# A change to a kernel

A Trainium2 kernel in Tile for eight cores. Each change is traced through the code before it is run; then its result is given, and at the end why.

## The inputs

From the reference program:

~~~python
kernel_name = 'mk_xattn_seq_d2_seqx_r8_c1c2a3'
~~~

The reference program's inputs, by name, type and shape, before any split over the cores:

~~~text
x: bfloat16 [128, 64, 160]
ctx_2048: bfloat16 [128, 64, 256]
L0_xattn_Wq: bfloat16 [160, 160]
L0_xattn_Wk: bfloat16 [160, 256]
L0_xattn_Wv: bfloat16 [160, 256]
L0_xattn_Wk_ip: bfloat16 [160, 256]
L0_xattn_Wv_ip: bfloat16 [160, 256]
L0_xattn_Wo: bfloat16 [160, 160]
L0_xattn_bo: bfloat16 [160]
L1_xattn_a1_wq: bfloat16 [160, 1280]
L1_xattn_a1_wk: bfloat16 [160, 1280]
L1_xattn_a1_wv: bfloat16 [160, 1280]
L1_xattn_a1_wo: bfloat16 [1280, 160]
L1_xattn_a1_bo: bfloat16 [160]
L1_xattn_a2_wq: bfloat16 [160, 1280]
L1_xattn_a2_wk: bfloat16 [256, 1280]
L1_xattn_a2_wv: bfloat16 [256, 1280]
L1_xattn_a2_wo: bfloat16 [1280, 160]
L1_xattn_a2_bo: bfloat16 [160]
L1_xattn_ff_w1: bfloat16 [160, 1280]
L1_xattn_ff_b1: bfloat16 [1280]
L1_xattn_ff_w2: bfloat16 [640, 160]
L1_xattn_ff_b2: bfloat16 [160]
L1_xattn_ln1_g: bfloat16 [160]
L1_xattn_ln1_b: bfloat16 [160]
L1_xattn_ln2_g: bfloat16 [160]
L1_xattn_ln2_b: bfloat16 [160]
L1_xattn_ln3_g: bfloat16 [160]
L1_xattn_ln3_b: bfloat16 [160]
~~~

## The kernel

This version passes the check below.

~~~python
import ml_dtypes
import numpy as np
from concourse import bass, mybir
BF = mybir.dt.bfloat16
F32 = mybir.dt.float32
I32 = mybir.dt.int32
AF = mybir.ActivationFunctionType
ALU = mybir.AluOpType
NT = 8
G = 2
TPG = NT // G
GT = TPG * 128
SHIFT = 28.0
VH = ((0, 8), (8, 16), (16, 20))
def input_shard_spec():
    return {
        "x": (("core_a", "core_b", "hbm"), None, None),
        "ctx_2048": (("core_a", "core_b", "hbm"), None, None),
    }
def kernel(tc, ins, outs):
    nc = tc.nc
    out = outs[0]
    W = {k.replace("L1_xattn_", ""): v for k, v in ins.items()}
    pools = [
        tc.tile_pool(name="const", bufs=1),
        tc.tile_pool(name="work", bufs=2),
        tc.tile_pool(name="pt", bufs=3),
        tc.tile_pool(name="small", bufs=4),
        tc.tile_pool(name="vp", bufs=3),
        tc.tile_pool(name="qk", bufs=5),
        tc.tile_pool(name="t2k", bufs=7),
        tc.tile_pool(name="psum", bufs=8, space=bass.MemoryType.PSUM),
    ]
    const, work, ptp, small, vp, qk, t2k, psum = [p.__enter__() for p in pools]
    load = {"act": 0.0, "dve": 0.0}
    def ps_f32():
        return psum.tile([128, 512], F32, tag="ps", name="ps")
    def ps_bf():
        return psum.tile([128, 1024], BF, tag="ps", name="ps")
    def ca(n):
        load["act"] += n * 0.833 + 60
    def cd(n, r=1.0):
        load["dve"] += n * 1.042 / r + 68
    def evac(o, i, n, bf=False):
        a = load["act"] + n * 0.833 + 60
        d = load["dve"] + n * 1.042 / (2 if bf else 1) + 68
        if a <= d:
            nc.scalar.copy(o, i)
            load["act"] = a
        else:
            nc.vector.tensor_copy(out=o, in_=i)
            load["dve"] = d
    ident_d = nc.inline_tensor(np.eye(128, dtype=ml_dtypes.bfloat16), name="ident_c")
    mk = np.zeros((128, 6), np.float32)
    for p in range(128):
        mk[p, (p % 32) // 8] = 1.0
        for v in range(2):
            mk[p, 4 + v] = float((p % 32) // 8 == 2 * ((p // 32) % 2) + v)
    mask_d = nc.inline_tensor(mk, name="mask_c")
    nc.scalar.preload_act_table_set("natural_log_exp_and_others")
    ident = const.tile([128, 128], BF, name="ident")
    mask = const.tile([128, 6], F32, name="mask")
    xf = W["x"][:].rearrange("b s c -> (b s) c").rearrange("(p t) c -> t p c", t=128)
    cf = W["ctx_2048"][:].rearrange("b s c -> (b s) c").rearrange("(p t) c -> t p c", t=128)
    w0 = {}
    cin = [t2k.tile([128, TPG, 256], BF, name="cin", tag="t2k") for g in range(G)]
    xin = [const.tile([128, TPG, 160], BF, name=f"xin{g}") for g in range(G)]
    for nm, kk in (("Wk", 256), ("Wq", 160), ("Wv", 256), ("Wo", 160)):
        w0[nm] = work.tile([128, 2, 256], BF, name="raw" + nm, tag="gt", bufs=4)
    nc.sync.dma_start(out=ident[:], in_=ident_d[:])
    nc.sync.dma_start(out=cin[0][:], in_=cf[:, 0:TPG])
    for nm in ("Wk", "Wq", "Wv", "Wo"):
        nc.scalar.dma_start(out=w0[nm][0:80, :, 0 : W["L0_xattn_" + nm].shape[1]], in_=W["L0_xattn_" + nm][:].rearrange("(k p) c -> p k c", p=80))
    nc.sync.dma_start(out=xin[0][:], in_=xf[:, 0:TPG])
    nc.sync.dma_start(out=mask[:], in_=mask_d[:])
    nc.sync.dma_start(out=cin[1][:], in_=cf[:, TPG:NT])
    nc.sync.dma_start(out=xin[1][:], in_=xf[:, TPG:NT])
    vec = const.tile([16, 256], BF, name="vec")
    nc.vector.memset(vec[:].bitcast(F32), 0.0)
    def bcast_row(nm):
        t = const.tile([128, 160], BF, name="bc_" + nm)
        nc.gpsimd.dma_start(t[:], W[nm][:].unsqueeze(0).broadcast_to([128, 160]))
        return t
    b_o0 = bcast_row("L0_xattn_bo")
    def load_w160(nm, n):
        t = const.tile([128, n], BF, name="w_" + nm)
        nc.sync.dma_start(out=t[:], in_=W[nm][0:128, :])
        if nm == "a1_wv":
            u = const.tile([128, 512], BF, name="wt_" + nm)
            for r, (h0, h1) in enumerate(VH):
                nc.sync.dma_start(out=u[32 * r : 32 * r + 32, 0 : (h1 - h0) * 64], in_=W[nm][128:160, h0 * 64 : h1 * 64])
            return t, u
        u = const.tile([128, 3, 128], BF, name="wt_" + nm)
        for r in range(4):
            nc.sync.dma_start(out=u[32 * r : 32 * r + 32, 0 : (13 - r) // 4, :],
                              in_=W[nm][128:160, :].rearrange("p (c n) -> p c n", n=128)[:, r:10:4, :])
        return t, u
    def load_w256(nm, n):
        t = const.tile([128, 2, n], BF, name="w_" + nm)
        nc.sync.dma_start(out=t[:], in_=W[nm][:].rearrange("(k p) n -> p k n", p=128))
        return t
    def load_wo(nm):
        t = const.tile([128, 10, 160], BF, name="w_" + nm)
        nc.sync.dma_start(out=t[:], in_=W[nm][:].rearrange("(k p) n -> p k n", p=128))
        return t
    for i, nm in enumerate(("ln1_g", "ln1_b", "ln2_g", "ln2_b", "ln3_g", "ln3_b")):
        nc.gpsimd.dma_start(vec[i : i + 1, 0:160], W[nm][:].unsqueeze(0))
        nc.gpsimd.dma_start(
            vec[i : i + 1, 160:256].rearrange("o (r c) -> o r c", r=3),
            W[nm][128:160].unsqueeze(0).unsqueeze(0).broadcast_to([1, 3, 32]),
        )
    nc.gpsimd.dma_start(vec[6:16, 0:128], W["ff_b1"][:].rearrange("(r c) -> r c", r=10))
    wk2 = load_w256("a2_wk", 1280)
    wv2 = load_w256("a2_wv", 1280)
    wq1 = load_w160("a1_wq", 1280)
    wk1 = load_w160("a1_wk", 1280)
    wv1 = load_w160("a1_wv", 1280)
    b_a1 = bcast_row("a1_bo")
    b_a2 = bcast_row("a2_bo")
    b_f2 = bcast_row("ff_b2")
    wo1 = load_wo("a1_wo")
    wq2 = load_w160("a2_wq", 1280)
    wo2 = load_wo("a2_wo")
    wf1 = load_w160("ff_w1", 1280)
    wf2 = const.tile([128, 5, 160], BF, name="wf2")
    nc.sync.dma_start(out=wf2[:], in_=W["ff_w2"][:].rearrange("(k p) n -> p k n", p=128))
    v0blk = const.tile([128, NT * 2, 10, 18], BF, name="v0blk")
    nc.vector.memset(v0blk[:].bitcast(F32), 0.0)
    nc.vector.memset(v0blk[0:64, :, :, 8:9], 1.0)
    nc.vector.memset(v0blk[64:128, :, :, 17:18], 1.0)
    NPT = 6
    ptb = [const.tile([128, 8, 128], BF, name=f"ptb{i}") for i in range(NPT)]
    for t in ptb:
        nc.gpsimd.memset(t[:].bitcast(F32), 0.0)
    ptn = [0]
    vcol = const.tile([128, 32], F32, name="vcol")
    def wT(nm, nk):
        t = const.tile([128, nk, 256], BF, name="T" + nm)
        raw = w0[nm]
        width = W["L0_xattn_" + nm].shape[1]
        ps = ps_bf()
        for k in range(nk):
            kw = min(128, width - 128 * k)
            for b in range(2):
                nc.tensor.transpose(ps[0:kw, k * 256 + 80 * b : k * 256 + 80 * b + 80], raw[0:80, b, 128 * k : 128 * k + kw], ident[0:80, 0:80])
        for k in range(nk):
            kw = min(128, width - 128 * k)
            if kw < 128:
                nc.vector.memset(t[:, k, :].bitcast(F32), 0.0)
            nc.vector.tensor_copy(out=t[0:kw, k, 0:160], in_=ps[0:kw, k * 256 : k * 256 + 160])
            nc.vector.tensor_copy(
                out=t[0:kw, k, 160:256].rearrange("p (r c) -> p r c", r=3),
                in_=ps[0:kw, k * 256 + 128 : k * 256 + 160].unsqueeze(1).broadcast_to([kw, 3, 32]),
            )
        return t
    xres = const.tile([128, NT, 160], F32, name="xres")
    rzall = const.tile([128, 3, NT, 20], F32, name="rzall")
    y = xin
    perm = const.tile([128, 2, 192], BF, name="perm")
    nc.gpsimd.memset(perm[:].bitcast(F32), 0.0)
    for sh in range(2):
        nc.gpsimd.tensor_copy(out=perm[:, sh, 64:128], in_=ident[:, sh:128:2])
    ctxT = [const.tile([128, 2, GT], BF, name=f"ctxT{g}") for g in range(G)]
    T0 = {}
    st = [dict() for _ in range(G)]
    def ln_a(g, li, bias, pr, newton=False):
        d = st[g]
        if pr == 0:
            d[("nh", li)] = t2k.tile([128, TPG, 256], BF, name="nh", tag="t2k")
            if li == 3:
                d["xb"] = t2k.tile([128, TPG, 256], BF, name="xb", tag="t2k")
        nh = d[("nh", li)]
        mv = small.tile([128, 2, 2], F32, name="mv")
        for k in range(2):
            sx = small.tile([128, 6], F32, name="st")
            nc.vector.bn_stats(out=sx[:], in_=xres[:, g * TPG + 2 * pr + k, :])
            nc.vector.bn_aggr(out=mv[:, k, :], in_=sx[:])
            cd(160)
            cd(10)
        rstd = small.tile([128, 2], F32, name="rstd")
        if newton:
            ve = small.tile([128, 2], F32, name="ve")
            ta = small.tile([128, 2], F32, name="ta")
            nc.vector.tensor_scalar(out=ve[:], in0=mv[:, :, 1], scalar1=1e-5, scalar2=None, op0=ALU.add)
            nc.vector.tensor_scalar(out=ta[:].bitcast(I32), in0=ve[:].bitcast(I32), scalar1=1, scalar2=None, op0=ALU.logical_shift_right)
            nc.vector.tensor_scalar(out=rstd[:].bitcast(I32), in0=ta[:].bitcast(I32), scalar1=-1, scalar2=0x5F3759DF, op0=ALU.mult, op1=ALU.add)
            for _ in range(3):
                nc.vector.tensor_tensor(out=ta[:], in0=rstd[:], in1=rstd[:], op=ALU.mult)
                nc.vector.scalar_tensor_tensor(out=ta[:], in0=ta[:], scalar=-0.5, in1=ve[:], op0=ALU.mult, op1=ALU.mult)
                nc.vector.scalar_tensor_tensor(out=rstd[:], in0=ta[:], scalar=1.5, in1=rstd[:], op0=ALU.add, op1=ALU.mult)
            cd(700)
        else:
            lnv = small.tile([128, 2], F32, name="lnv")
            nc.scalar.activation(lnv[:], mv[:, :, 1], AF.Ln, bias=1e-5)
            nc.scalar.activation(rstd[:], lnv[:], AF.Exp, scale=-0.5)
            ca(200)
        for k in range(2):
            i = 2 * pr + k
            xt = xres[:, g * TPG + i, :]
            kw = dict(scalar1=mv[:, k, 0:1], scalar2=rstd[:, k : k + 1], op0=ALU.subtract, op1=ALU.mult)
            nc.vector.tensor_scalar(out=nh[:, i, 0:128], in0=xt[:, 0:128], **kw)
            nc.vector.tensor_scalar(out=nh[:, i, 128:256].rearrange("p (r c) -> p r c", r=4),
                                    in0=xt[:, 128:160].unsqueeze(1).broadcast_to([128, 4, 32]), **kw)
            cd(250)
            cd(60)
        for k in range(2):
            p = g * TPG + 2 * pr + k
            nc.gpsimd.tensor_tensor(out=d["xb"][:, 2 * pr + k, 0:160] if li == 3 else xres[:, p, :], in0=xres[:, p, :], in1=bias[:], op=ALU.add)
    def ln_b(g, li, t0=0, t1=TPG):
        nh = st[g][("nh", li)]
        ps = [ps_bf(), ps_bf()]
        n = (t1 - t0) * 128
        for k in range(2):
            for i in range(t0, t1):
                o = (i - t0) * 128
                nc.tensor.transpose(ps[k][:, o : o + 128], nh[:, i, 128 * k : 128 * k + 128], ident[:])
        if t0 == 0:
            st[g]["nT"] = [work.tile([128, GT], BF, name=f"nT{k}", bufs=3) for k in range(2)]
        nT = st[g]["nT"]
        c = 2 * (li - 1)
        ts = slice(128 * t0, 128 * t1)
        nc.vector.tensor_scalar(out=nT[0][:, ts], in0=ps[0][:, 0:n], scalar1=vcol[:, c : c + 1], scalar2=vcol[:, c + 1 : c + 2],
                                op0=ALU.mult, op1=ALU.add)
        nc.scalar.activation(nT[1][:, ts], ps[1][:, 0:n], AF.Identity, scale=vcol[:, 16 + c : 17 + c], bias=vcol[:, 17 + c : 18 + c])
        cd(n, 2)
        ca(n + 200)
    def unit160(items):
        banks = [ps_f32() for _ in items]
        for b, (lhs, rhs, lt, rt, w) in enumerate(items):
            nc.tensor.matmul(banks[b][:, 0:w], lt, rt, start=True, stop=False)
        for b, (lhs, rhs, lt, rt, w) in enumerate(items):
            nc.tensor.matmul(banks[b][:, 0:w], lhs, rhs, start=False, stop=True)
        return banks
    def tail_item(g, wt, c, ts=slice(0, GT)):
        w, u = wt
        nT = st[g]["nT"]
        r = slice(32 * (c % 4), 32 * (c % 4) + 32)
        return (w[:, c * 128 : c * 128 + 128], nT[0][:, ts], u[r, c // 4, :], nT[1][r, ts], ts.stop - ts.start)
    def projT_unit(g, chunks):
        chunks = sorted(chunks, key=lambda z: z[2] % 4)
        banks = unit160([tail_item(g, wt, c) for _, wt, c in chunks])
        for (dst, _, c), ps in zip(chunks, banks):
            evac(dst[:, c, :], ps[:], 512)
    def projV_unit(g, V, wv, i):
        nT = st[g]["nT"]
        w, u = wv
        ts = slice(128 * i, 128 * i + 128)
        items = []
        for r, (h0, h1) in enumerate(VH):
            n = (h1 - h0) * 64
            rs = slice(32 * r, 32 * r + 32)
            items.append((nT[0][:, ts], w[:, h0 * 64 : h1 * 64], nT[1][rs, ts], u[rs, 0:n], n))
        for (h0, h1), ps in zip(VH, unit160(items)):
            evac_v(V, i, h0, h1, ps)
    def evac_v(V, i, h0, h1, ps):
        n = (h1 - h0) * 64
        evac(V[:, i, h0:h1, 0:64], ps[:, 0:n].rearrange("p (h d) -> p h d", d=64), n)
    def new_v():
        V = vp.tile([128, TPG, 20, 65], BF, name="V", tag="V")
        nc.gpsimd.memset(V[:, :, :, 64:65], 1.0)
        return V
    def new_qk():
        return qk.tile([128, 10, GT], BF, name="QK", tag="qk")
    def seg_qkv1(g):
        d = st[g]
        def first():
            d["Q"], d["K"], d["V"] = new_qk(), new_qk(), new_v()
        units = [[("Q", c) for c in range(0, 4)], [("K", c) for c in range(0, 4)], [("Q", c) for c in range(4, 8)],
                 [("K", c) for c in range(4, 8)], [("Q", 8), ("Q", 9), ("K", 8), ("K", 9)]]
        segs = []
        for u, cs in enumerate(units):
            def f(u=u, cs=cs):
                if u == 0:
                    first()
                if u == 4:
                    for n in ("Q", "K"):
                        projT_unit(g, [(d[n], wq1 if n == "Q" else wk1, c) for n2, c in cs if n2 == n])
                else:
                    projT_unit(g, [(d[n], wq1 if n == "Q" else wk1, c) for n, c in cs])
            segs.append(f)
        for i in range(TPG):
            segs.append(lambda i=i: projV_unit(g, d["V"], wv1, i))
        return segs
    def seg_q2(g):
        d = st[g]
        segs = []
        for cs in (range(0, 4), range(4, 8), range(8, 10)):
            def f(cs=cs):
                if cs[0] == 0:
                    d["Q2"] = new_qk()
                projT_unit(g, [(d["Q2"], wq2, c) for c in cs])
            segs.append(f)
        return segs
    def seg_kv2(g):
        d = st[g]
        segs = []
        for c in range(0, 10, 2):
            def f(c=c):
                if c == 0:
                    d["K2"], d["V2"] = new_qk(), new_v()
                for cc in (c, c + 1):
                    ps = ps_f32()
                    for k in range(2):
                        nc.tensor.matmul(ps[:], wk2[:, k, cc * 128 : cc * 128 + 128], ctxT[g][:, k, :], start=(k == 0), stop=(k == 1))
                    evac(d["K2"][:, cc, :], ps[:], 512)
            segs.append(f)
        for i in range(TPG):
            def f(i=i):
                for h0, h1 in VH:
                    ps = ps_f32()
                    n = (h1 - h0) * 64
                    for k in range(2):
                        nc.tensor.matmul(ps[:, 0:n], ctxT[g][:, k, 128 * i : 128 * i + 128], wv2[:, k, h0 * 64 : h1 * 64],
                                         start=(k == 0), stop=(k == 1))
                    evac_v(d["V2"], i, h0, h1, ps)
            segs.append(f)
        return segs
    def seg_attn(g, Qn, Kn, Vn, wo, li, bias, by_dma):
        d = st[g]
        pj = [(i, j) for i in range(TPG) for j in range(10)]
        loc = {}
        def S(u):
            ps = [ps_f32(), ps_f32()]
            pt = ptb[ptn[0] % NPT]
            ptn[0] += 1
            for s, (i, j) in enumerate(pj[4 * u : 4 * u + 4]):
                for hp in range(2):
                    r = slice(64 * hp, 64 * hp + 64)
                    nc.tensor.matmul(ps[hp][:, 128 * s : 128 * s + 128], d[Kn][r, j, 128 * i : 128 * i + 128],
                                     d[Qn][r, j, 128 * i : 128 * i + 128], start=True, stop=True)
                    loc[(i, 2 * j + hp)] = (pt, 4 * hp + s)
            for hp in range(2):
                v = ps[hp][:].rearrange("p (s q) -> p s q", q=128)
                for bp in range(2):
                    r = slice(64 * bp, 64 * bp + 64)
                    nc.scalar.activation(pt[r, 4 * hp : 4 * hp + 4, r], v[r, :, r], AF.Exp, bias=-SHIFT, scale=0.125)
                    ca(256)
        def PV(i):
            on = work.tile([128, 20, 64], BF, name="On")
            d[("on", i)] = on
            for h0, h1 in ((0, 7), (7, 14), (14, 20)):
                n = h1 - h0
                po = ps_f32()
                for h in range(h0, h1):
                    pt, sl = loc[(i, h)]
                    nc.tensor.matmul(po[:, (h - h0) * 65 : (h - h0) * 65 + 65], pt[:, sl, :], d[Vn][:, i, h, :], start=True, stop=True)
                pov = po[:, 0 : n * 65].rearrange("p (j d) -> p j d", d=65)
                rz = rzall[:, li - 1, g * TPG + i, h0:h1]
                nc.vector.reciprocal(out=rz, in_=pov[:, :, 64])
                nc.vector.tensor_tensor(out=on[:, h0:h1, :], in0=pov[:, :, 0:64], in1=rz.unsqueeze(2).broadcast_to([128, n, 64]), op=ALU.mult)
                cd(n * 64)
                cd(40)
        def T(i):
            on = d[("on", i)]
            OT = work.tile([128, 10, 128], BF, name="OT", bufs=3)
            d[("OT", i)] = OT
            if by_dma:
                nc.sync.dma_start_transpose(out=OT[:], in_=on[:].rearrange("p h d -> p (h d)"))
                return
            for b in range(2):
                ps = ps_bf()
                for j in range(5):
                    nc.tensor.transpose(ps[:, j * 128 : j * 128 + 128], on[:, 2 * (5 * b + j) : 2 * (5 * b + j) + 2, :].rearrange("p j d -> p (j d)"), ident[:])
                evac(OT[:, 5 * b : 5 * b + 5, :], ps[:, 0:640].rearrange("p (j q) -> p j q", q=128), 640, True)
        def WO(i):
            p = g * TPG + i
            pw = ps_f32()
            for j in range(10):
                nc.tensor.matmul(pw[:, 0:160], d[("OT", i)][:, j, :], wo[:, j, :], start=(j == 0), stop=(j == 9))
            nc.vector.tensor_tensor(out=xres[:, p, :], in0=pw[:, 0:160], in1=xres[:, p, :], op=ALU.add)
            cd(160)
            if i % 2 == 1:
                ln_a(g, li, bias, i // 2, newton=(li == 3 and g == 1))
        return [
            lambda: (S(0), S(1)), lambda: (S(2), S(3)), lambda: (PV(0), T(0) if by_dma else None),
            lambda: (S(4), S(5)), lambda: (PV(1), T(1) if by_dma else T(0)),
            lambda: (S(6), S(7)), lambda: (WO(0), PV(2), T(2) if by_dma else T(1)),
            lambda: (S(8), S(9)), lambda: (WO(1), PV(3), T(3) if by_dma else T(2)),
            lambda: (WO(2), None if by_dma else T(3)), lambda: WO(3),
        ]
    def seg_l0(g):
        d = st[g]
        p0 = g * TPG
        def a0():
            xr = t2k.tile([128, TPG, 256], BF, name="xr", tag="t2k")
            nc.vector.tensor_copy(out=xr[:, :, 0:160], in_=xin[g][:])
            for r in range(3):
                nc.vector.tensor_copy(out=xr[:, :, 160 + 32 * r : 192 + 32 * r], in_=xin[g][:, :, 128:160])
            for i in range(TPG):
                nc.gpsimd.tensor_tensor(out=xres[:, p0 + i, :], in0=xin[g][:, i, :], in1=b_o0[:], op=ALU.add)
            ps = ps_bf()
            for k in range(2):
                for i in range(TPG):
                    nc.tensor.transpose(ps[:, k * 512 + i * 128 : k * 512 + i * 128 + 128], cin[g][:, i, 128 * k : 128 * k + 128], ident[:])
            evac(ctxT[g][:], ps[:].rearrange("p (k t) -> p k t", k=2), 1024, True)
            ps = ps_bf()
            for k in range(2):
                for i in range(TPG):
                    nc.tensor.transpose(ps[:, k * 512 + i * 128 : k * 512 + i * 128 + 128], xr[:, i, 128 * k : 128 * k + 128], ident[:])
            xT = t2k.tile([128, 2, GT], BF, name="xT", tag="t2k")
            evac(xT[:], ps[:].rearrange("p (k t) -> p k t", k=2), 1024, True)
            d["xT"] = xT
        def kq(which):
            w, src = (T0["Wk"], ctxT[g]) if which == "k0" else (T0["Wq"], d["xT"])
            dst = t2k.tile([128, 2, GT], BF, name=which, tag="t2k")
            for c in range(2):
                ps = ps_f32()
                for k in range(2):
                    nc.tensor.matmul(ps[:], w[:, k, c * 128 : c * 128 + 128], src[:, k, :], start=(k == 0), stop=(k == 1))
                evac(dst[:, c, :], ps[:], 512)
            d[which] = dst
            if which == "k0":
                km = work.tile([128, 2 * TPG, 4, 64], BF, name="km", tag="km", bufs=2)
                km1 = work.tile([128, TPG, 2, 64], BF, name="km1", bufs=2)
                for v in range(4):
                    nc.vector.tensor_scalar(out=km[:, :, v, :], in0=dst[:, 0, :].rearrange("p (b k) -> p b k", k=64),
                                            scalar1=mask[:, v : v + 1], scalar2=None, op0=ALU.mult)
                    cd(200)
                for bp in range(2):
                    r = slice(64 * bp, 64 * bp + 64)
                    for v in range(2):
                        nc.vector.tensor_scalar(out=km1[r, :, v, :], in0=dst[r, 1, :].rearrange("p (i b k) -> p i b k", b=2, k=64)[:, :, bp, :],
                                                scalar1=mask[r, 4 + v : 5 + v], scalar2=None, op0=ALU.mult)
                        cd(100)
                d["km"], d["km1"] = km, km1
        def v0():
            for bb in range(2):
                ps = ps_f32()
                for b4 in range(4):
                    b = 4 * bb + b4
                    for hp in range(2):
                        for k in range(2):
                            nc.tensor.matmul(ps[64 * hp : 64 * hp + 64, b4 * 80 : b4 * 80 + 80],
                                             ctxT[g][:, k, b * 64 : b * 64 + 64],
                                             T0["Wv"][:, k, 0:160].rearrange("p (j h d) -> p h j d", h=2, d=8)[:, hp],
                                             start=(k == 0), stop=(k == 1))
                for hp in range(2):
                    evac(v0blk[64 * hp : 64 * hp + 64, g * 2 * TPG + 4 * bb : g * 2 * TPG + 4 * bb + 4, :, 9 * hp : 9 * hp + 8].rearrange("p b j d -> p (b j) d"),
                         ps[64 * hp : 64 * hp + 64, 0:320].rearrange("p (bj d) -> p bj d", d=8), 320)
        def s0(i, half):
            km, km1, q0 = d["km"], d["km1"], d["q0"]
            pts = d.setdefault(("pts", i), {})
            ps = [ps_f32(), ps_f32()]
            pt = ptp.tile([128, 2, 320], BF, name="pt")
            for s in range(5):
                for bk in range(2):
                    rg = 2 * half + bk
                    r = slice(32 * rg, 32 * rg + 32)
                    if s < 4:
                        bp, v = s // 2, s % 2
                        jj, c = 2 * rg + v, 0
                        lt = km[r, 2 * i + bp, 2 * v : 2 * v + 2, :]
                    else:
                        bp, jj, c = half, 8 + bk, 1
                        lt = km1[r, i, :, :]
                    t0 = i * 128 + bp * 64
                    nc.tensor.matmul(ps[bk][:, s * 64 : s * 64 + 64], lt.rearrange("p v k -> p (v k)"), q0[r, c, t0 : t0 + 64], start=True, stop=True)
                    pts[(bp, jj)] = pt[:, bk, s * 64 : s * 64 + 64]
            for bk in range(2):
                nc.scalar.activation(pt[:, bk, :], ps[bk][:, 0:320], AF.Exp, scale=float(1.0 / np.sqrt(8.0)))
                ca(320)
        def pv0(i0):
            if i0 == 0:
                d["on0"] = t2k.tile([128, TPG, 256], BF, name="on0", tag="t2k")
                nc.gpsimd.memset(d["on0"][:, :, 160:256], 0.0)
            for i in (i0, i0 + 1):
                po = ps_f32()
                for (bp, jj), sl in sorted(d[("pts", i)].items(), key=lambda z: (z[0][1], z[0][0])):
                    nc.tensor.matmul(po[64 * bp : 64 * bp + 64, jj * 18 : jj * 18 + 18],
                                     sl, v0blk[:, 2 * (p0 + i) + bp, jj, :], start=True, stop=True)
                pov = po[:, 0:180].rearrange("p (h d) -> p h d", d=9)
                rz = rzall[:, 0, p0 + i, :]
                nc.vector.reciprocal(out=rz, in_=pov[:, :, 8])
                cd(120)
                nc.vector.tensor_tensor(out=d["on0"][:, i, 0:160].rearrange("p (h d) -> p h d", d=8), in0=pov[:, :, 0:8],
                                        in1=rz.unsqueeze(2).broadcast_to([128, 20, 8]), op=ALU.mult)
                cd(160)
        def t0():
            on = d["on0"]
            ps = ps_bf()
            for k in range(2):
                for i in range(TPG):
                    nc.tensor.transpose(ps[:, k * 512 + i * 128 : k * 512 + i * 128 + 128], on[:, i, 128 * k : 128 * k + 128], ident[:])
            oT = t2k.tile([128, 2, GT], BF, name="oT", tag="t2k")
            evac(oT[:], ps[:].rearrange("p (k t) -> p k t", k=2), 1024, True)
            d["oT"] = oT
        def wo0():
            for pr in range(2):
                pw = ps_f32()
                for i in range(2):
                    t = 2 * pr + i
                    for k in range(2):
                        nc.tensor.matmul(pw[:, i * 160 : i * 160 + 160], d["oT"][:, k, t * 128 : t * 128 + 128],
                                         T0["Wo"][:, k, 0:160], start=(k == 0), stop=(k == 1))
                nc.vector.tensor_tensor(out=xres[:, p0 + 2 * pr : p0 + 2 * pr + 2, :], in0=pw[:, 0:320].rearrange("p (i c) -> p i c", c=160),
                                        in1=xres[:, p0 + 2 * pr : p0 + 2 * pr + 2, :], op=ALU.add)
                cd(320)
            for pr in range(2):
                ln_a(g, 1, b_a1, pr)
        segs = [a0, lambda: kq("k0"), lambda: kq("q0"), v0]
        for i in range(TPG):
            for half in range(2):
                segs.append(lambda i=i, half=half: s0(i, half))
                if i == 2 and half == 0:
                    segs.append(lambda: pv0(0))
        segs += [lambda: pv0(2), t0, wo0]
        return segs
    def seg_ff(g, t0, t1):
        d = st[g]
        ts = slice(128 * t0, 128 * t1)
        n = 128 * (t1 - t0)
        def f1(cs):
            order = sorted([(c + 5, 0) for c in cs] + [(c, 1) for c in cs], key=lambda z: z[0] % 4)
            banks = dict(zip(order, unit160([tail_item(g, wf1, c, ts) for c, _ in order])))
            for c in cs:
                gt = work.tile([128, GT], BF, name="gt", bufs=4)
                nc.scalar.activation(gt[:, 0:n], banks[(c + 5, 0)][:, 0:n], AF.Gelu, bias=vcol[:, 11 + c : 12 + c])
                ca(n + 140)
                nc.vector.scalar_tensor_tensor(out=d["aT"][:, c, ts], in0=banks[(c, 1)][:, 0:n], scalar=vcol[:, 6 + c : 7 + c], in1=gt[:, 0:n],
                                               op0=ALU.add, op1=ALU.mult)
                cd(n + 60)
        def f2(pr):
            pw = ps_f32()
            p = g * TPG + 2 * pr
            for sh in range(2):
                o = pw[:, sh * 160 : sh * 160 + 160]
                for t in range(2):
                    nc.tensor.matmul(o, perm[:, sh, 64 - 64 * t : 192 - 64 * t], d["xb"][:, 2 * pr + t, 0:160], start=(t == 0), stop=False)
                for c in range(5):
                    nc.tensor.matmul(o, d["aT"][:, c, 256 * pr + sh : 256 * pr + 256 : 2], wf2[:, c, :], start=False, stop=(c == 4))
            evac(y[g][:, 2 * pr : 2 * pr + 2, :], pw[:, 0:320].rearrange("p (i c) -> p i c", c=160), 320)
            cd(320)
            send(g, pr)
        def first():
            if t0 == 0:
                d["aT"] = work.tile([128, 5, GT], BF, name="aT", tag="km", bufs=2)
            f1((0, 2))
        return [first, lambda: f1((1, 3)), lambda: f1((4,))] + [lambda pr=pr: f2(pr) for pr in range(t0 // 2, t1 // 2)]
    def mix(a, b):
        out = []
        run([lambda f=f: out.append(f) for f in a], [lambda f=f: out.append(f) for f in b])
        return out
    def run(a, b=()):
        a, b = list(a), list(b)
        n, m = len(a), len(b)
        ib = 0
        for k, f in enumerate(a):
            f()
            while ib < m and (ib + 1) * n <= (k + 1) * m:
                b[ib]()
                ib += 1
        for f in b[ib:]:
            f()
    of = out[:].rearrange("b s c -> (b s) c").rearrange("(r q p s) c -> p q r (s c)", r=8, q=4, s=2)
    cc = None
    ev = {}
    def send(g, pr):
        k = 2 * g + pr
        cc.remote_dma_broadcast_einops(ev[k][:], y[g][:, 2 * pr : 2 * pr + 2, :].rearrange("p a b -> p (a b)"), remote_sem=cc.sems[k],
                                       repeat="R p f -> S p R f")
    def store(k):
        cc.wait_inc(cc.sems[k], 16, acquire=[ev[k][:]])
        for h in range(2):
            nc.sync.dma_start(out=of[:, k, 4 * h : 4 * h + 4], in_=ev[k][:, 4 * h : 4 * h + 4])
    with tc.manual_schedule(engines={mybir.EngineType.PE}):
        for nm in ("Wk", "Wq", "Wv", "Wo"):
            T0[nm] = wT(nm, 2)
        la, lb = seg_l0(0), seg_l0(1)
        k2a, k2b = seg_kv2(0), seg_kv2(1)
        qa, qb = seg_qkv1(0), seg_qkv1(1)
        run(la[0:4])
        run(la[4:], mix(lb[0:7], k2a[0:5]))
        pv = ps_bf()
        nc.tensor.transpose(pv[:, 0:16], vec[:, 0:128], ident[0:16, 0:16])
        nc.tensor.transpose(pv[:, 16:32], vec[:, 128:256], ident[0:16, 0:16])
        nc.vector.tensor_copy(out=vcol[:], in_=pv[:, 0:32])
        run(lb[7:10], k2a[5:9])
        ln_b(0, 1)
        run(lb[10:], qa[0:5])
        a1a, a1b = [seg_attn(g, "Q", "K", "V", wo1, 2, b_a2, True) for g in range(G)]
        run(qa[5:])
        run(a1a[0:2])
        ln_b(1, 1)
        run(a1a[2:9], qb)
        run([a1b[0], a1b[1], a1a[9], a1b[2], a1b[3], a1a[10]], k2b[0:2])
        run(a1b[4:9], [k2b[2], lambda: ln_b(0, 2)] + seg_q2(0))
        a2a, a2b = [seg_attn(g, "Q2", "K2", "V2", wo2, 3, b_f2, g == 0) for g in range(G)]
        run([a2a[0], a2a[1], k2b[3], a1b[9], a2a[2], a2a[3], a1b[10]], k2b[4:6])
        run(a2a[4:9], k2b[6:9] + [lambda: ln_b(1, 2)])
        et = [qk.tile([128, 2, 8, 320], BF, name="ev", tag="qk") for g in range(G)]
        for k in range(4):
            ev[k] = et[k // 2][:, k % 2]
        with tc.collective(replica_groups=[list(range(8))], shared_outs=[e[:] for e in et], sems=4) as cc:
            fa, fb0, fb1 = seg_ff(0, 0, 4), seg_ff(1, 0, 2), seg_ff(1, 2, 4)
            with tc.manual_schedule(engines={mybir.EngineType.PE, mybir.EngineType.Activation}):
                q2b = seg_q2(1)
                run([q2b[0], q2b[1], a2a[9], a2b[0], q2b[2], a2b[1], a2a[10], a2b[2], a2b[3], a2b[4], a2b[5]])
                ln_b(0, 3)
                run([a2b[7], a2b[6], fa[0], a2b[8]])
                run(fa[1:])
                store(0)
                store(1)
                ln_b(1, 3, 0, 2)
                run([a2b[9], fb0[0], a2b[10]])
                run(fb0[1:])
                ln_b(1, 3, 2, 4)
                store(2)
                run(fb1)
                store(3)
    for p in reversed(pools):
        p.__exit__(None, None, None)
~~~

## The check

Each version is built for the chip and then run in the instruction-level simulator with its race detector on. The run must end, and the outputs must be finite and agree with the reference within bounds. A version can fail by a data race, a semaphore race, a deadlock, NaN or inf, wrong values, a read of memory that it has not written, or a refusal by the build. The simulator fills memory that was never written with NaN and refuses most reads of bytes that still belong to an earlier tile. Tile gives a tile its slot at its first write; tiles of one tag take their slots in the order in which the code first writes them, while other ready work may be reordered; a deadlock over slots is found when the kernel is built.

## Change 1, to the kernel above

~~~diff
--- before.py
+++ after.py
@@ -24,14 +24,13 @@
     pools = [
         tc.tile_pool(name="const", bufs=1),
         tc.tile_pool(name="work", bufs=2),
-        tc.tile_pool(name="pt", bufs=3),
         tc.tile_pool(name="small", bufs=4),
         tc.tile_pool(name="vp", bufs=3),
         tc.tile_pool(name="qk", bufs=5),
         tc.tile_pool(name="t2k", bufs=7),
         tc.tile_pool(name="psum", bufs=8, space=bass.MemoryType.PSUM),
     ]
-    const, work, ptp, small, vp, qk, t2k, psum = [p.__enter__() for p in pools]
+    const, work, small, vp, qk, t2k, psum = [p.__enter__() for p in pools]
     load = {"act": 0.0, "dve": 0.0}
     def ps_f32():
         return psum.tile([128, 512], F32, tag="ps", name="ps")
@@ -336,7 +335,7 @@
                     nc.scalar.activation(pt[r, 4 * hp : 4 * hp + 4, r], v[r, :, r], AF.Exp, bias=-SHIFT, scale=0.125)
                     ca(256)
         def PV(i):
-            on = work.tile([128, 20, 64], BF, name="On")
+            on = work.tile([128, 20, 64], BF, name="On", tag="oo", bufs=6)
             d[("on", i)] = on
             for h0, h1 in ((0, 7), (7, 14), (14, 20)):
                 n = h1 - h0
@@ -352,7 +351,7 @@
                 cd(40)
         def T(i):
             on = d[("on", i)]
-            OT = work.tile([128, 10, 128], BF, name="OT", bufs=3)
+            OT = work.tile([128, 10, 128], BF, name="OT", tag="oo", bufs=6)
             d[("OT", i)] = OT
             if by_dma:
                 nc.sync.dma_start_transpose(out=OT[:], in_=on[:].rearrange("p h d -> p (h d)"))
@@ -441,7 +440,9 @@
             km, km1, q0 = d["km"], d["km1"], d["q0"]
             pts = d.setdefault(("pts", i), {})
             ps = [ps_f32(), ps_f32()]
-            pt = ptp.tile([128, 2, 320], BF, name="pt")
+            if half == 0:
+                d[("pt", i)] = work.tile([128, 2, 2, 320], BF, name="pt", tag="oo", bufs=6)
+            pt = d[("pt", i)][:, half]
             for s in range(5):
                 for bk in range(2):
                     rg = 2 * half + bk
@@ -562,7 +563,7 @@
         cc.wait_inc(cc.sems[k], 16, acquire=[ev[k][:]])
         for h in range(2):
             nc.sync.dma_start(out=of[:, k, 4 * h : 4 * h + 4], in_=ev[k][:, 4 * h : 4 * h + 4])
-    with tc.manual_schedule(engines={mybir.EngineType.PE}):
+    with tc.manual_schedule(engines={mybir.EngineType.PE, mybir.EngineType.Activation, mybir.EngineType.DVE}):
         for nm in ("Wk", "Wq", "Wv", "Wo"):
             T0[nm] = wT(nm, 2)
         la, lb = seg_l0(0), seg_l0(1)
~~~

### Trace

1. The diff, hunk by hunk.
 - Pools: the `pt` pool (3 bufs of [128, 2, 320] BF) goes, and `ptp` leaves the unpacked list.
 - `PV`: `On` moves from its own tag (2 bufs) to tag `oo`, 6 bufs, in `work`.
 - `T`: `OT` moves from its own tag (3 bufs) to `oo`.
 - `s0`: one [128, 2, 2, 320] tile per `i`, made at `half == 0`, tag `oo`; each half is `d[("pt", i)][:, half]`.
 - Outer `manual_schedule`: PE alone becomes PE, Activation and DVE.

2. Pool list. Seven pools remain and seven names are unpacked: `const, work, small, vp, qk, t2k, psum`. The order matches. `ptp` was used only in `s0`, and that line is replaced. Closed.

3. Space. `On` is 20·64·2 = 2560 B per partition, `OT` 10·128·2 = 2560 B, the new pt 2·2·320·2 = 2560 B. The new tag costs 6·2560 = 15360 B. The old ones cost 2·2560 + 3·2560 + 3·1280 = 16640 B. The total shrinks, and the three users of the tag have equal sizes.

4. Who writes each pt byte before `pv0` reads it? For half 0, `rg` is 0 and 1, so `s < 4` gives `jj` 0 to 3 with both `bp`, and `s == 4` gives `bp = 0`, `jj` 8 and 9. For half 1, `jj` is 4 to 7 with both `bp`, then `bp = 1`, `jj` 8 and 9. That is 20 + 20 = 40 slices, all columns of both halves, and each is written by `nc.scalar.activation(pt[:, bk, :], ...)` over all 320 columns. `half == 0` precedes `half == 1` for every `i`, so `d[("pt", i)]` exists when half 1 looks it up. The key `("pt", i)` differs from `("pts", i)`, and `d` is per group. Slicing a slice is also what `xt[:, 0:128]` does. The matmul operand is still a [128, 64] slice with unit step, and the activation output is SBUF bf16. Legal.

5. Does `oo` run out of slots in L0? A pt now lives from `s0(i, 0)` to `pv0`. `run(la[4:], mix(lb[0:7], k2a[0:5]))` has 12 against 12 entries, so it alternates. The mix is a0, k0, kv, q0, kv, v0, s0(0,0), kv, s0(0,1), kv, s0(1,0), kv.
 - Trips 1, 3, 5: pt a0, a1, a2 are created; 3 live.
 - Trip 6: `pv0(0)` of group 0 ends a0 and a1; 1 live.
 - Trip 7: b0; trip 8: a3; 3 live.
 - Trip 10: `pv0(2)` ends a2 and a3; trip 11: b1; 2 live.
 - `lb[7:10]`: b2 makes 3, then `pv0(0)` ends b0 and b1. `lb[10:]`: b3 makes 2, then `pv0(2)` leaves 0.
 The peak is 3 of 6.

6. Attention by DMA. Entry 2 makes On0 and OT0, and On0 ends with the transpose. Entry 4 adds On1 and OT1: OT0, On1, OT1 live, 3. Entry 6 runs `WO(0)` first, ending OT0, then On2 and OT2. Entry 8 ends OT1 and makes On3, OT3. OT2 and OT3 remain. Next come `a1a[9]` (ends OT2), `a1b[2]` (On, OT beside OT3: 3), `a1a[10]` (ends OT3). The join of a1b with a2a has the same form: `a1b[9]` precedes `a2a[2]`. Peak 3.

7. Last attention, `by_dma` False. `a2a[9]` and `a2a[10]` precede `a2b[2]`, so the tag is empty there. `a2b[2]`: On0. `a2b[4]`: On1, then OT0; 3 live, and On0 ends. `a2b[6]`: `WO(0)` ends OT0, then On2 and OT1, 3 at most. `a2b[8]` and `a2b[9]` repeat it. Even if slots went round strictly, tile n would need tile n−6 dead: OT3 would wait for OT0 (dead at entry 6), and pt b2 for a0 (dead at trip 6). No cycle over `oo` appears.

8. Could reuse of an `oo` slot race, say a DMA transpose writing where PE still reads a pt? All three uses are plain `tile()` objects with accesses inside the traced code, and a tile's release depends on all its accessors, the transposing DMA included. The hand-over is thus ordered. All transposes stay on `nc.sync`, so the Trainium skill's warning on two transposing streams from different queues is not touched.

9. Does fixing ACT and DVE to code order close a cycle in another tag? Before, a later ACT or DVE reader could run ahead to free a slot; now it cannot pass a waiting instruction of its own engine, so I check whether each tag fits in code order, which is enough.
 - `ps` (8): `unit160` takes at most 4 banks and evacuates them in the same segment; `S(0), S(1)` take 2 each, the first pair consumed by its Exp before `S(1)`. Fits.
 - `qk` (5): K2a, Qa, Ka, then Qb and Kb during `run(a1a[2:9], qb)`: 5. K2b comes after `a1a[7]`, the last reader of Qa and Ka: 4. Q2a makes 5. Q2b comes after `a1b[7]`, the last reader of Qb and Kb: 4. The two `ev` tiles come after `a2a[7]` has finished with Q2a and K2a: K2b, Q2b, ev, ev = 4. Fits.
 - `vp` (3): V2a, Va, Vb = 3; V2b follows `a1a[8]`, Va's last reader. Fits exactly.

10. The remaining tags.
 - `t2k` (7): cin0, cin1, xr in `a0`; later q0a, xT, k0 or q0b; then q0a, q0b, on0. Late, nh and xb for two groups give at most 4. Well below 7.
 - `km` (2): km of group 0 lives to `s0a(3,1)`, km of group 1 makes 2, and both are dead before `aT`. The two `aT` tiles make 2. `km1` (2) fits alike.
 - `gt` (4): four raw weights, finished in `wT` before L0; then one `gt` per `f1` column.
 - `nT` (3): the pair of one group is read out before the next group's `ln_b`. `qa[5:]` precedes `ln_b(1, 1)`, and `q2b` precedes `ln_b(0, 3)`. At most 2 tiles even if they shared a tag.
 - `small` (4): `ln_a` uses its statistics before it returns.
 So code order itself is an executable order for every tag.

11. Does code order on DVE or ACT meet a wait on work written later? `t0` waits for Pool's memset of `on0`, written above it; `xres` updates wait for Pool adds written above; `vcol` is copied before `ln_b(0, 1)`. `f2` reads `xb`, filled by Pool in the earlier `ln_a`. `store(k)` follows its `send`. Every dependency points backward.

12. The inner `manual_schedule` still names PE and Activation. Whether DVE stays fixed inside it is not printed. With DVE free, step 7's counts leave at least 3 of 6 slots spare; with DVE fixed, steps 9 to 11 cover it. Neither reading adds an unordered access. The `load` totals in `evac` do not change, so each evacuation stays on the same engine.

13. Weighing. No fault was found. The riskiest new access is the shared `oo` slot under three ordered engines. It is closed by `pv0(0)` standing after `s0(2, 0)` and by `WO(i)` standing before `PV(i + 2)`, which hold the tag to 3 live tiles of 6. The tags `qk` and `vp` fit exactly in code order. The forecast is a pass, with a small remainder for the nested schedule.

Verdict before the run: it passes the check (chance of passing: 88 in 100).

### Result

The version passed the check.

## Why change 1 passed

A near version deadlocked:

~~~text
concourse.bass_interp.DeadlockException: Deadlock detected!
Tile V_1777 (needed by I-1778, InstMemset from kernel.py::260) is waiting for a slot of tag 'V' (without tag= or offset=, a tile's tag is its name) of pool 'vp' (bufs=3); all of that tag's slots are held by V_1003, V_1356, V_466.
Tile pt_833 (needed by I-844, InstActivation from kernel.py::460) is waiting for a slot of tag 'pt' (without tag= or offset=, a tile's tag is its name) of pool 'pt' (bufs=3); all of that tag's slots are held by pt_626, pt_679, pt_759.
[cut]
~~~

From that version to this one:

~~~diff
--- before.py
+++ after.py
@@ -25,5 +25,4 @@
         tc.tile_pool(name="const", bufs=1),
         tc.tile_pool(name="work", bufs=2),
-        tc.tile_pool(name="pt", bufs=3),
         tc.tile_pool(name="small", bufs=4),
         tc.tile_pool(name="vp", bufs=3),
@@ -32,5 +31,5 @@
         tc.tile_pool(name="psum", bufs=8, space=bass.MemoryType.PSUM),
     ]
-    const, work, ptp, small, vp, qk, t2k, psum = [p.__enter__() for p in pools]
+    const, work, small, vp, qk, t2k, psum = [p.__enter__() for p in pools]
     load = {"act": 0.0, "dve": 0.0}
     def ps_f32():
@@ -337,5 +336,5 @@
                     ca(256)
         def PV(i):
-            on = work.tile([128, 20, 64], BF, name="On")
+            on = work.tile([128, 20, 64], BF, name="On", tag="oo", bufs=6)
             d[("on", i)] = on
             for h0, h1 in ((0, 7), (7, 14), (14, 20)):
@@ -353,5 +352,5 @@
         def T(i):
             on = d[("on", i)]
-            OT = work.tile([128, 10, 128], BF, name="OT", bufs=3)
+            OT = work.tile([128, 10, 128], BF, name="OT", tag="oo", bufs=6)
             d[("OT", i)] = OT
             if by_dma:
@@ -442,5 +441,7 @@
             pts = d.setdefault(("pts", i), {})
             ps = [ps_f32(), ps_f32()]
-            pt = ptp.tile([128, 2, 320], BF, name="pt")
+            if half == 0:
+                d[("pt", i)] = work.tile([128, 2, 2, 320], BF, name="pt", tag="oo", bufs=6)
+            pt = d[("pt", i)][:, half]
             for s in range(5):
                 for bk in range(2):
~~~

The easiest place to break is the run from `s0(1, 1)` to `pv0(0)`, now that the outer `manual_schedule` puts PE, Activation and DVE in code order. The first four half-tiles, for `i` 0 and 1, are read only by `pv0(0)`, which follows `s0(2, 0)`. With tag `oo`, `bufs=6` and one tile per `i`, `s0(1, 1)` writes into a tile already held, and only `s0(2, 0)` opens a third.

The near version had `tc.tile_pool(name="pt", bufs=3)` and one tile per half. Its message has `pt_833`, for I-844, an activation, waiting on `pt_626`, `pt_679` and `pt_759`. Counting the ids through the printed order, these are group 1's `(0,0)`, `(0,1)` and `(1,0)`, with `pt_833` its `(1,1)`. That Exp then heads Activation, and Activation's evacuations behind it cannot free PSUM. Up to `pv0(0)`, PE opens 2 + 3 + 2 + 3 + 1 = 11 banks. By the totals in `evac`, DVE takes two of the six V2 evacuations, which leaves 9 banks for 8, so PE stops before `pv0(0)` can release a slot. Group 0's `(1,1)` met the same three full slots, but there 2 + 2 + 2 + 2 + 1 = 9 banks less three evacuated by DVE leaves 6, so PE reached `pv0(0)`, whose matmuls for `i` 0 release two slots.

The wait on `V_1777` is likely downstream: it is the later V2 of group 1. The first kernel also had three pt slots, but only PE was fixed there, so other Activation work could pass the waiting Exp. The slot rule comes from the message and the code.

On a chip. No chip run of this version is shown, and a pass in the simulator leaves that open.

The trace in hindsight. Step 5 decided it: recounted, the tag peaks at 3 live pt tiles of 6.

Step 4 is false: "20 + 20 = 40 slices". Each half has 5·2 = 10, so 20 in all; coverage still holds.

Step 7 is false for the attention it treats: "OT3 would wait for OT0". The order without DMA is On0, On1, OT0, On2, OT1, On3, OT2, OT3, so six back from OT3 is On1, which ends in `a2b[6]`. OT0 is right only for the DMA order.

Step 12 left open whether DVE stays fixed inside the inner schedule; the pass shows the nesting builds and runs, not which reading holds. Step 9 did not count the banks open between `s0(1, 1)` and `pv0(0)`; the pass settles that they suffice.

To carry over. When a manual schedule is widened to the engine that writes a rotating tile, count in code order the tiles written before the oldest one's last access, and the PSUM banks that later work holds behind a blocked write.
